# A change to a kernel

A Trainium2 kernel in raw Bass. Each change is traced through the code before it is run; then its result is given, and at the end why.

## The inputs

From the reference program:

~~~python
kernel_name = 'mk_decoder_postln_d1_seqx_r8_bb0b5a'
~~~

The reference program's inputs, by name, type and shape:

~~~text
x: float32 [16, 128, 128]
ctx_1024: float32 [16, 128, 128]
L0_attn_Wq: float32 [128, 128]
L0_attn_bq: float32 [128]
L0_attn_Wk: float32 [128, 128]
L0_attn_bk: float32 [128]
L0_attn_Wv: float32 [128, 128]
L0_attn_bv: float32 [128]
L0_attn_Wo: float32 [128, 128]
L0_attn_bo: float32 [128]
L0_attn_Weq: float32 [128, 128]
L0_attn_beq: float32 [128]
L0_attn_Wek: float32 [128, 128]
L0_attn_bek: float32 [128]
L0_attn_amp_w: float32 [16, 128]
L0_attn_amp_b: float32 [16]
L0_attn_ph_w: float32 [16, 128]
L0_attn_ph_b: float32 [16]
L0_attn_mix_w: float32 [16, 8, 8]
L0_attn_mix_b: float32 [16, 8]
L0_attn_ln_g: float32 [128]
L0_attn_ln_b: float32 [128]
L0_xattn_Wq: float32 [128, 128]
L0_xattn_bq: float32 [128]
L0_xattn_Wk: float32 [128, 128]
L0_xattn_bk: float32 [128]
L0_xattn_Wv: float32 [128, 128]
L0_xattn_bv: float32 [128]
L0_xattn_Wo: float32 [128, 128]
L0_xattn_bo: float32 [128]
L0_ffn_gate_w: float32 [16, 128]
L0_ffn_w1: float32 [16, 128, 64]
L0_ffn_w3: float32 [16, 128, 64]
L0_ffn_w2: float32 [16, 64, 128]
~~~

## The kernel

This version passes the check below. Parts that the changes do not touch are left out, as marked.

~~~python
import math
from contextlib import ExitStack
import concourse.bass as bass
from concourse import mybir
F32 = mybir.dt.float32
BF16 = mybir.dt.bfloat16
U8 = mybir.dt.uint8
ACT = mybir.ActivationFunctionType
ALU = mybir.AluOpType
AX = mybir.AxisListType
NB = 16
S = 128
D = 128
H = 16
HD = D // H
# ... lines 16 to 19 left out
SCALE = 1.0 / math.sqrt(HD)
ENT = 0.5
DECAY = 0.1
SUP = 0.3
GH = 4
NG = H // GH
# ... lines 26 to 33 stand in the diff
WQ, WEQ, WK, WEK, WV, WO, XQ, XK, XV, XO = range(10)
VSZ = 2 * D + 2 * H
class Batch:
    def __init__(self, pair, par):
        self.pair, self.par = pair, par
        self.n = pair * 2 + par
# ... lines 40 to 43 left out
    def live(self):
        return not isinstance(self.n, int) or 0 <= self.n < NB
def unit_back(b, g, lag):
    q = g - lag
    return b.back(-(q // NG)), q % NG
def build(nc, a, k, out):
    with ExitStack() as ctx:
        def sb(name, shape, dt=F32):
            return ctx.enter_context(nc.sbuf_tensor(name, shape, dt))
        def sem(name):
            return ctx.enter_context(nc.semaphore(name))
# ... lines 55 to 63 stand in the diff
        wn = sb("wn", [128, 10, D])
        gates_n = sb("gates_n", [48, D])
        bias_rows = sb("bias_rows", [7, D])
        bias_perm = sb("bias_perm", [7, D])
        mix_n = sb("mix_n", [128, HD])
        mix_bd_n = sb("mix_bd_n", [128, H, HD])
        mix_bd = sb("mix_bd", [128, D])
        bv_cols = sb("bv_cols", [128, 128])
        wqk1 = sb("wqk1", [128, 2, 2, HD, H])
# ... lines 73 to 76 left out
        bias_t = sb("bias_t", [128, 8])
# ... lines 78 to 87 left out
        x_t = sb("x_t", [128, NB * S])
        c_t = sb("c_t", [128, NB * S])
# ... lines 90 to 93 left out
        ph_t = sb("ph_t", [128, 6, NB, H])
        coef = sb("coef", [128, 2, NB, H])
        minus_half = sb("minus_half", [128, NB])
        eps_col = sb("eps_col", [128, 1])
        waiter = sb("waiter", [128, 4])
        half_pi = sb("half_pi", [128, 1])
# ... lines 100 to 117 stand in the diff
        pvs = sb("pvs", [128, NG, S])
        rden = sb("rden", [128, H])
        attn_o = sb("attn_o", [128, D])
        attn_ot = sb("attn_ot", [128, D])
        res = sb("res", [128, D])
# ... lines 123 to 131 left out
        st = sb("st", [128, NB * S], BF16)
        scratch = stk[0][:].rearrange("p a h u t -> p (a h u t)").bitcast(F32)
# ... lines 134 to 144 left out
        bank = [ctx.enter_context(nc.psum_tensor(f"bank{i}", [128, 512], F32)) for i in range(8)]
# ... lines 146 to 152 left out
        in_feat = sem("in_feat")
# ... lines 154 to 156 left out
        pool_const = sem("pool_const")
        pe_set = sem("pe_set")
        dve_set = sem("dve_set")
        act_set = sem("act_set")
        gate_step = sem("gate_step")
# ... lines 162 to 170 stand in the diff
                self.proj_ev = sem(f"proj_ev{n}")
                self.ent_ev = sem(f"ent_ev{n}")
                self.high = sem(f"high{n}")
                self.rest = sem(f"rest{n}")
                self.mid = sem(f"mid{n}")
                self.low = sem(f"low{n}")
                self.spilled = [sem(f"spilled{n}{p}") for p in range(2)]
                self.stacked = [sem(f"stacked{n}{p}") for p in range(2)]
                self.scores = sem(f"scores{n}")
                self.picked = sem(f"picked{n}")
                self.maxed = sem(f"maxed{n}")
                self.shifted = sem(f"shifted{n}")
                self.exped = sem(f"exped{n}")
                self.turned = sem(f"turned{n}")
                self.turned_ev = sem(f"turned_ev{n}")
                self.v_ready = sem(f"v_ready{n}")
                self.v_step = sem(f"v_step{n}")
                self.pv = sem(f"pv{n}")
                self.pv_ev = sem(f"pv_ev{n}")
                self.o_tok = sem(f"o_tok{n}")
                self.normed = sem(f"normed{n}")
                self.norm_step = sem(f"norm_step{n}")
                self.o_t = sem(f"o_t{n}")
                self.o_t_ev = sem(f"o_t_ev{n}")
                self.o_out = sem(f"o_out{n}")
# ... lines 196 to 203 stand in the diff
        x1_out = sem("x1_out")
        v2_mm = sem("v2_mm")
        v2_ready = sem("v2_ready")
        xb2 = sem("xb2")
        turn2 = sem("turn2")
# ... lines 209 to 221 left out
        ftail = sem("ftail")
        fst = sem("fst")
        inner_g = sem("inner_g")
        frs = sem("frs")
        FT = 10
# ... lines 227 to 233 stand in the diff
        block = ctx.enter_context(nc.Block())
        @block.sync
        def _(sp):
            sp.dma_start(ident[:], k["ident"]).then_inc(in_const, 16)
            def load_x(c, done):
                sp.dma_start(x_tok[:, 4 * c:4 * c + 4, :],
# ... lines 240 to 242 left out
            for i, n in enumerate(names):
                sp.dma_start(wn[:, i, :], a[n]).then_inc(in_qk if i < 4 else in_w, 16)
# ... lines 245 to 248 left out
            for c in range(4):
                sp.dma_start(c_tok[:, 4 * c:4 * c + 4, :],
                             a["ctx_1024"][4 * c:4 * c + 4].rearrange("b t d -> t b d")).then_inc(in_c, 16)
            sp.dma_start(sel_f[:], k["sel"].rearrange("p (c m) -> p c m", c=KC)).then_inc(in_ffn, 16)
            sp.dma_start(w1[:].rearrange("p (e i) -> p e i", e=NE),
                         a["L0_ffn_w1"].rearrange("e h i -> h e i")).then_inc(in_ffn, 16)
            sp.dma_start(w3[:].rearrange("p (e i) -> p e i", e=NE),
                         a["L0_ffn_w3"].rearrange("e h i -> h e i")).then_inc(in_ffn, 16)
# ... lines 257 to 282 stand in the diff
                        sp.dma_start(dst[(at + r) * n:(at + r + 1) * n, 0, :], src[0, part]
                                     ).then_inc(L.stacked[b.par], 16)
                    sp.dma_start(dst[at * n:(at + reps) * n, 1, :],
                                 src[1, 0:reps].rearrange("c r x -> (c r) x")
                                 ).then_inc(L.stacked[b.par], 16)
            def attention(L):
                def pair(p):
                    for par in range(2):
# ... lines 291 to 298 stand in the diff
                with sp.Fori(1, NB // 2 - 1) as p:
                    pair(p)
                pair(NB // 2 - 1)
            attention(L1)
            attention(L2)
            with sp.Fori(0, NCH) as c:
                sp.wait_ge(ftail, c * FT + FT)
                sp.dma_start(out[bass.ds(c * 4, 4)].rearrange("b t d -> t b d"), fout[:]).then_inc(stored, 16)
            sp.wait_ge(stored, 16 * NCH)
        @block.gpsimd
        def _(pool):
            def rows(dst, src):
                n = src.shape[0]
                pool.dma_start(dst, src.unsqueeze(0).broadcast_to([128, n])).then_inc(in_rows, 16)
            for r, n in enumerate(("L0_attn_bq", "L0_attn_beq", "L0_attn_bk", "L0_attn_bek", "L0_xattn_bq",
                                   "L0_xattn_bk", "L0_attn_bv")):
                pool.dma_start(bias_rows[r:r + 1, :], a[n].unsqueeze(0)).then_inc(in_bias, 16)
            rows(row_in[:, 0:D], a["L0_attn_bv"])
            rows(row_in[:, D:2 * D], a["L0_attn_mix_b"].rearrange("h o -> (h o)"))
            rows(row_in[:, 2 * D:2 * D + H], a["L0_attn_amp_b"])
            rows(row_in[:, 2 * D + H:VSZ], a["L0_attn_ph_b"])
            rows(bo1[:], a["L0_attn_bo"])
            rows(ln_g[:], a["L0_attn_ln_g"])
# ... lines 322 to 327 stand in the diff
                pool.memset(vmix[p][:, :, 1, :], 1.0)
            def remainder(L, b):
                pool.wait_ge(L.high, b.n + 1)
                if not isinstance(b.n, int) or b.n >= 1:
                    pool.wait_ge(L.low, b.n)
                pool.tensor_tensor(rest[:, :, L.kinds, :], pf[:, :, L.kinds, :], parts[b.par][:, :, 0, L.kinds, :],
                                   ALU.subtract).then_inc(L.rest, 1)
            def lowest(L, b):
                pool.wait_ge(L.mid, b.n + 1)
                with nc.allow_low_precision(reason="the third of three parts"):
                    pool.tensor_tensor(parts[b.par][:, :, 2, L.kinds, :], rest[:, :, L.kinds, :],
                                       parts[b.par][:, :, 1, L.kinds, :], ALU.subtract).then_inc(L.low, 1)
            def mix_values(b):
                if isinstance(b.n, int) and b.n == 0:
                    pool.wait_ge(gate_step, 12)
                if not isinstance(b.n, int) or b.n >= 2:
                    pool.wait_ge(L1.pv, NG * b.n - NG)
                row = vsz[:, bass.ds(b.n, 1), :].rearrange("p b n -> p (b n)")
                val = row[:, 0:D]
                sup = row[:, D:2 * D].rearrange("p (h f) -> p h f", f=HD)
                c1 = coef[:, 0, bass.ds(b.n, 1), :].rearrange("p b h -> p (b h)").unsqueeze(2)
                c2 = coef[:, 1, bass.ds(b.n, 1), :].rearrange("p b h -> p (b h)").unsqueeze(2)
                ma = mixa[:].rearrange("p (h f) -> p h f", f=HD)
                mb = mixb[:].rearrange("p (h f) -> p h f", f=HD)
                pool.tensor_tensor(ma, sup, c1.broadcast_to([128, H, HD]), ALU.mult).then_inc(L1.v_step, 1)
                pool.tensor_tensor(mb[:, :, 1:HD], sup[:, :, 0:HD - 1], c2.broadcast_to([128, H, HD - 1]),
                                   ALU.mult).then_inc(L1.v_step, 1)
                pool.tensor_tensor(mb[:, :, 0:1], sup[:, :, HD - 1:HD], c2, ALU.mult).then_inc(L1.v_step, 1)
                pool.wait_ge(L1.v_step, b.n * 4 + 3)
                pool.tensor_tensor(mixc[:], mixa[:], mixb[:], ALU.add).then_inc(L1.v_step, 1)
                pool.wait_ge(L1.v_step, b.n * 4 + 4)
                pool.tensor_tensor(vmix[b.par][:, :, 0, :], mixc[:].rearrange("p (h f) -> p h f", f=HD),
                                   val.rearrange("p (h f) -> p h f", f=HD), ALU.add).then_inc(L1.v_ready, 1)
            def inverse_root(b, which, step):
                pool.wait_ge(L1.tail, b.n * TAIL1 + step)
                if not isinstance(b.n, int) or which == 1 or b.n >= 1:
                    pool.wait_ge(L1.rstd, b.n * 2 + which)
                pool.tensor_tensor(veps[:, 0:1], mv[:, which, 1:2], eps_col[:, 0:1], ALU.add).then_inc(L1.var_eps, 1)
# ... lines 366 to 368 left out
            def power(L, b, which, step, per, steps):
                pool.wait_ge(L.tail, b.n * steps + step)
# ... lines 371 to 395 left out
            pool.tensor_tensor(xb_all[:], x_tok[:], bo1[:].unsqueeze(1).broadcast_to([128, NB, D]),
                               ALU.add).then_inc(pool_set, 1)
            pool.tensor_tensor(xl_all[:], x_tok[:], ln_b[:].unsqueeze(1).broadcast_to([128, NB, D]),
                               ALU.add).then_inc(pool_set, 1)
# ... lines 400 to 405 left out
            def residual_bias(lo, hi):
                pool.wait_ge(x1_out, hi)
                pool.tensor_tensor(xb_all[:, lo:hi, :], x1[:, lo:hi, :],
                                   bo2[:].unsqueeze(1).broadcast_to([128, hi - lo, D]), ALU.add).then_inc(xb2, 1)
# ... lines 410 to 419 left out
            def values2(b):
                if isinstance(b.n, int) and b.n < 2:
                    pool.wait_ge(L1.pv, NG * NB)
                    pool.wait_ge(v2_ready, 4)
                else:
                    pool.wait_ge(L2.pv, NG * b.n - NG)
                pool.tensor_copy(vmix[b.par][:, :, 0, :],
                                 v2_all[:, bass.ds(b.n, 1), :].rearrange("p b (h f) -> p (b h) f", f=HD)
# ... lines 428 to 458 left out
        def _(pe):
            def project(L, b, decayed):
                if not isinstance(b.n, int) or b.n >= 1:
                    pe.wait_ge(L.proj_ev, b.n * 2)
                    if decayed:
                        pe.wait_ge(L.ent_ev, b.n * 2)
                xt = x_t[:, bass.ds(b.n * S, S)]
                if decayed:
                    for side in range(2):
                        for ent in range(2):
                            m = pe.matmul(bank[6][:, 256 * side + 128 * ent:256 * side + 128 * ent + 128],
                                          wqk1[:, side, ent, :, :].rearrange("p f h -> p (f h)"),
                                          xt, start=True, stop=True)
                else:
                    pe.matmul(bank[6][:, 0:128], xw_t[:, 0, :], xt, start=True, stop=True)
                    m = pe.matmul(bank[6][:, 128:256], xw_t[:, 1, :], c_t[:, bass.ds(b.n * S, S)],
                                  start=True, stop=True)
                m.then_inc(L.proj_done, 1)
            def score(L, b, g, decayed):
                u = b.n * NG + g
                if g == 0:
                    pe.wait_ge(L.stacked[b.par], b.pair * L.stack_step + L.stack_step)
                if not isinstance(u, int) or u >= 2:
                    pe.wait_ge(L.exped, u - 1)
                ops = stk[b.par][:, :, :, 0, :] if decayed else stk2[b.par]
                for j in range(GH):
                    m = pe.matmul(bank[g % 2][:, 128 * j:128 * j + 128], ops[:, 0, GH * g + j, :],
                                  ops[:, 1, GH * g + j, :], start=(j == 0), stop=True,
                                  skip_group_check=True)
                if decayed:
                    if not isinstance(u, int) or u >= 1:
                        pe.wait_ge(L.picked, u)
                    for j in range(GH):
                        m = pe.matmul(bank[2][:, 128 * j:128 * j + 128], stk[b.par][:, 0, GH * g + j, 1, :],
                                      stk[b.par][:, 1, GH * g + j, 1, :], start=True, stop=True)
                m.then_inc(L.scores, 1)
            def subtract_max(L, b, g):
                u = b.n * NG + g
                pe.wait_ge(L.maxed, u + 1)
                pe.matmul(bank[g % 2][:].rearrange("p (h t) -> p h t", h=GH), neg_ident[:],
                          shift[:, g % 2, :].unsqueeze(2).broadcast_to([128, GH, S]),
                          start=False, stop=True, skip_group_check=True).then_inc(L.shifted, 1)
            def turn(L, b, g):
                u = b.n * NG + g
                pe.wait_ge(L.exped, u + 1)
                if not isinstance(u, int) or u >= 1:
                    pe.wait_ge(L.turned_ev, u)
                for j in range(GH):
                    t = pe.transpose(bank[3][:, 128 * j:128 * j + 128], prob[g % 2][:, j, :], ident[:])
                t.then_inc(L.turned, 1)
            def weigh(L, b, g):
                u = b.n * NG + g
                pe.wait_ge(L.turned_ev, u + 1)
                if g == 0:
                    pe.wait_ge(L.v_ready, b.n + 1)
                    if not isinstance(b.n, int) or b.n >= 2:
                        pe.wait_ge(L.pv_ev, b.n - 1)
                for j in range(GH):
# ... lines 517 to 535 left out
            def slot(L, p, par, decayed, w, steps):
                bb = Batch(p, par)
                for g in range(NG):
# ... lines 539 to 551 left out
                    if g == (2 if decayed else 1) and bb.back(3).live:
                        out_product(L, bb.back(3), w)
            def pair(L, p, decayed, w, steps):
                for par in range(2):
                    slot(L, p, par, decayed, w, steps)
            def attention(L, decayed, w, steps, after_second, before_last, before_end):
                pair(L, 1, decayed, w, steps)
                after_second()
                with pe.Fori(2, 6) as p:
                    pair(L, p, decayed, w, steps)
                pair(L, 6, decayed, w, steps)
                if L is L2:
                    route_first()
                pair(L, 7, decayed, w, steps)
                before_last()
                pair(L, 8, decayed, w, steps)
# ... lines 568 to 573 left out
            pe.wait_ge(dve_set, DV_BIAS)
# ... lines 575 to 582 left out
            pe.wait_ge(dve_set, DV_QK)
# ... lines 584 to 594 left out
            pe.wait_ge(dve_set, DV_MIX)
# ... lines 596 to 599 left out
            pe.wait_ge(dve_set, DV_SUP)
# ... lines 601 to 609 left out
            pe.wait_ge(dve_set, DV_WALL)
            pe.wait_ge(act_set, 4)
            for b in range(NB):
                if b >= 4:
                    pe.wait_ge(dve_set, DV_WALL + b - 3)
# ... lines 615 to 620 left out
            def turn_chunk(x, c, to, done):
                for j in range(4):
                    t = pe.transpose(bank[to][:, 128 * j:128 * j + 128], x[:, 4 * c + j, :], ident[:])
                t.then_inc(done, 1)
            def project_first():
                pe.wait_ge(L1.proj_ev, 2 * NB)
                pe.wait_ge(L1.ent_ev, 2 * NB)
# ... lines 628 to 634 left out
            def project_second():
                project(L2, Batch(0, 1), False)
                pe.wait_ge(L1.picked, NG * NB)
                values2(0)
                pe.wait_ge(L1.exped, NG * NB)
# ... lines 640 to 652 left out
            def logits(lo, hi, to):
                for b in range(lo, hi):
                    m = pe.matmul(bank[to][:, NE * (b - lo):NE * (b - lo) + NE], x_t[:, 128 * b:128 * b + 128],
                                  gate_t[:], start=True, stop=True)
                m.then_inc(route_mm, 1)
            def turn_shares(half, to):
                pe.wait_ge(route, (half + 1) * RT_S3)
                for j in range(NB // 2):
                    t = pe.transpose(bank[to][0:48, 64 * j:64 * j + 64].bitcast(BF16),
# ... lines 662 to 681 left out
            pe.wait_ge(L2.exped, NG * NB)
            pe.wait_ge(L2.turned_ev, NG * NB)
# ... lines 684 to 687 left out
            def up(c, kk):
                u = c * KC + kk
                late = not isinstance(u, int) or u >= 2
                xt = x_t[:, bass.ds(c * TC, TC)]
# ... lines 692 to 700 left out
                pe.matmul(bank[4 + kk % 2][:], sel[:, kk, :], st[:, bass.ds(c * TC, TC)], start=True, stop=True
                          ).then_inc(up_mm, 1)
            def down_product(c, kk):
                u = c * KC + kk
                pe.wait_ge(glu_s, u + 1)
                if kk == 0 and (not isinstance(c, int) or c >= 1):
# ... lines 707 to 712 left out
            def chunk(c):
                for kk in range(KC):
# ... lines 715 to 717 left out
                    elif not isinstance(c, int) or c >= 1:
                        down_product(c - 1, KC - 1)
                    if isinstance(c, int):
# ... lines 721 to 736 left out
            chunk(1)
            pe.wait_ge(route_ev, 2)
            with pe.Fori(2, NCH) as c:
                chunk(c)
# ... lines 741 to 748 stand in the diff
                act.dma_start(gates_n[16 * r:16 * r + 16, :], a[n]).then_inc(in_small, 16)
            def take_projection(L, b, decayed):
                act.wait_ge(L.proj_done, b.n + 1)
                if not isinstance(b.n, int) or b.n >= 1:
                    act.wait_ge(L.rest, b.n)
                layer = 0 if decayed else 1
                at = 256 if decayed else 128
                act.activation(pf[:, 0, 0, :], bank[6][:, 0:128], ACT.Identity, bias=bias_q[:, layer:layer + 1],
                               scale=SCALE).then_inc(L.proj_ev, 1)
                col = 2 if decayed else 5
                act.activation(pf[:, 1, 0, :], bank[6][:, at:at + 128], ACT.Identity,
                               bias=bias_t[:, col:col + 1]).then_inc(L.proj_ev, 1)
            def high(L, b, decayed):
                act.wait_ge(L.proj_ev, b.n * 2 + 2)
                if decayed:
                    act.wait_ge(L.ent_ev, b.n * 2 + 2)
                if not isinstance(b.n, int) or b.n >= 2:
                    act.wait_ge(L.spilled[b.par], b.pair * L.spill_step)
                act.copy(parts[b.par][:, :, 0, L.kinds, :], pf[:, :, L.kinds, :]).then_inc(L.high, 1)
            def middle(L, b):
                act.wait_ge(L.rest, b.n + 1)
                act.copy(parts[b.par][:, :, 1, L.kinds, :], rest[:, :, L.kinds, :]).then_inc(L.mid, 1)
            def exponent(L, b, g):
                u = b.n * NG + g
                act.wait_ge(L.shifted, u + 1)
                if not isinstance(u, int) or u >= 2:
                    act.wait_ge(L.turned, u - 1)
                elif L is L2:
                    act.wait_ge(L1.turned, NG * NB)
                act.activation(prob[g % 2][:].rearrange("p h t -> p (h t)"), bank[g % 2][:], ACT.Exp
                               ).then_inc(L.exped, 1)
            def take_turned(L, b, g):
                u = b.n * NG + g
                act.wait_ge(L.turned, u + 1)
                if not isinstance(u, int) or u >= 2:
                    act.wait_ge(L.pv, u - 1)
                elif L is L2:
                    act.wait_ge(L1.pv, NG * NB)
                act.copy(prob_t[g % 2][:].rearrange("p h t -> p (h t)"), bank[3][:]).then_inc(L.turned_ev, 1)
            def take_pv(L, b):
                act.wait_ge(L.pv, b.n * NG + NG)
                if not isinstance(b.n, int) or b.n >= 1:
                    act.wait_ge(L.o_tok, b.n)
                elif L is L2:
                    act.wait_ge(L1.o_tok, NB)
                act.copy(pvs[:].rearrange("p g t -> p (g t)"), bank[4 + b.par][:]).then_inc(L.pv_ev, 1)
            def take_out(L, b):
                act.wait_ge(L.o_t, b.n + 1)
                if not isinstance(b.n, int) or b.n >= 1:
                    act.wait_ge(L.o_out, b.n)
                elif L is L2:
                    act.wait_ge(L1.o_out, NB)
                act.copy(attn_ot[:], bank[7][:, 0:128]).then_inc(L.o_t_ev, 1)
            def slot(L, p, par, decayed):
                bb = Batch(p, par)
                for g in range(NG):
                    if g == 2 and bb.back(-3).live:
                        take_projection(L, bb.back(-3), decayed)
# ... lines 807 to 811 left out
                    if g == 3 and bb.back(-3).live:
                        high(L, bb.back(-3), decayed)
# ... lines 814 to 817 left out
                    if L is L2 and isinstance(p, int) and (p, par, g) == (7, 0, 0):
                        route_exponent(0, NB // 2, 2)
                    if g == (1 if decayed else 0) and bb.back(3).live:
                        take_out(L, bb.back(3))
            def pair(L, p, decayed):
                for par in range(2):
                    slot(L, p, par, decayed)
            def attention(L, decayed, after_second, before_last, before_end):
                pair(L, 1, decayed)
                after_second()
                with act.Fori(2, 6) as p:
                    pair(L, p, decayed)
                pair(L, 6, decayed)
                if L is L2:
                    route_first()
                pair(L, 7, decayed)
                before_last()
                pair(L, 8, decayed)
# ... lines 836 to 843 left out
            act.wait_ge(dve_set, DV_COLS)
# ... lines 845 to 856 left out
            act.wait_ge(dve_set, DV_WALL + NB)
            act.activation(ph_t[:, 0], vsz[:, :, 2 * D:2 * D + H], ACT.Tanh, scale=0.5).then_inc(gate_step, 1)
            act.activation(ph_t[:, 1], vsz[:, :, 2 * D + H:VSZ], ACT.Tanh).then_inc(gate_step, 1)
            act.wait_ge(gate_step, 2)
            act.activation(ph_t[:, 3], ph_t[:, 1], ACT.Abs, scale=math.pi / 2).then_inc(gate_step, 1)
            act.activation(ph_t[:, 2], ph_t[:, 1], ACT.Sin, scale=math.pi / 2).then_inc(gate_step, 1)
            act.wait_ge(gate_step, 4)
            act.activation(ph_t[:, 4], ph_t[:, 3], ACT.Sin, scale=-1.0, bias=half_pi[:, 0:1]).then_inc(gate_step, 1)
# ... lines 865 to 872 left out
            def take_x1():
                for c in range(3):
                    take_chunk(c, 6, turn1, turn1_ev)
                act.wait_ge(L1.rest, NB)
                for p in range(2):
                    act.wait_ge(L1.spilled[p], NB // 2 * L1.spill_step)
# ... lines 879 to 900 left out
            def gate(c, kk):
                u = c * KC + kk
                act.wait_ge(gate_mm, u + 1)
                if not isinstance(u, int) or u >= 2:
# ... lines 905 to 921 left out
        def _(dve):
            made = [0]
            def step(ins):
                made[0] += 1
                ins.then_inc(dve_set, 1)
                return made[0]
            def after(n):
                dve.wait_ge(dve_set, n)
            def carry(n=0):
                dve.memset(waiter[:, n:n + 1], 0.0)
            def entangled(b):
                dve.wait_ge(L1.proj_ev, b.n * 2 + 2)
# ... lines 934 to 946 stand in the diff
                                     bias_rows[:].rearrange("r (h f) -> r f h", f=HD)))
            assert n == DV_BIAS
            dve.wait_ge(pe_set, PE_QK)
            for i in range(4):
                n = step(dve.tensor_copy(wqk1[:, i // 2, i % 2, :, :],
                                         bank[0][:, 128 * i:128 * i + 128].rearrange("p (h f) -> p f h", f=HD)))
            assert n == DV_QK
            dve.wait_ge(pe_set, PE_BIAS)
            step(dve.tensor_copy(bias_t[:, 0:6], bank[3][:, 128:134]))
            n = step(dve.tensor_copy(bias_t[:, 6:7], bank[3][:, 141:142]))
            after(n)
            step(dve.tensor_scalar(bias_q[:, 0:1], bias_t[:, 0:1], SCALE, None, ALU.mult))
            n = step(dve.tensor_scalar(bias_q[:, 1:2], bias_t[:, 4:5], SCALE, None, ALU.mult))
            assert n == DV_COLS
            dve.wait_ge(in_small, 5 * 16)
            n = step(dve.tensor_tensor(mix_bd_n[:], mix_n[:].unsqueeze(1).broadcast_to([128, H, HD]),
                                       head_mask[:].unsqueeze(2).broadcast_to([128, H, HD]), ALU.mult))
            assert n == DV_MIX
            step(dve.memset(st[:], 0.0))
# ... lines 966 to 978 stand in the diff
            for i in range(2):
                step(dve.tensor_copy(xw_t[:, i, :].rearrange("p (f h) -> p f h", h=H),
                                     bank[1][:, 256 + 128 * i:384 + 128 * i].rearrange("p (h f) -> p f h", f=HD)))
            dve.wait_ge(pe_set, PE_W)
            step(dve.tensor_copy(xw_t[:, 2:4, :].rearrange("p a n -> p (a n)"), bank[2][:, 0:256]))
            step(dve.tensor_copy(wall[:, 2 * D:VSZ], bank[2][:, 256:288]))
            step(dve.tensor_copy(gate_t[:], bank[2][:, 288:304]))
            dve.wait_ge(pe_set, PE_MIX)
            n = step(dve.tensor_copy(mix_bd[:], bank[3][:, 0:128]))
            assert n == DV_SUP
            entangled(Batch(0, 1))
            dve.wait_ge(in_rows, 9 * 16)
            step(dve.tensor_copy(row_bias[:, 0:D], row_in[:, 0:D]))
            step(dve.tensor_copy(row_bias[:, 2 * D:VSZ], row_in[:, 2 * D:VSZ]))
            dve.wait_ge(pe_set, PE_SUP)
            step(dve.tensor_copy(wall[:, D:2 * D], bank[0][:, 0:128]))
            n = step(dve.tensor_tensor(row_bias[:, D:2 * D], bank[0][:, 128:256], row_in[:, D:2 * D], ALU.add))
            assert n == DV_WALL
            entangled(Batch(1, 0))
            after(n)
            for b in range(NB):
                dve.wait_ge(pe_set, PE_VSZ + b + 1)
                n = step(dve.tensor_tensor(vsz[:, b, :], bank[b % 4][:, 0:VSZ], row_bias[:], ALU.add))
# ... lines 1002 to 1004 left out
            for p in range(2):
                n = step(dve.memset(bank[4 + p][:], 0.0))
            assert n == DV_END
            def mixing_factors():
                dve.wait_ge(gate_step, 5)
                dve.tensor_scalar(ph_t[:, 5], ph_t[:, 0], SUP / 2, SUP / 2, ALU.mult, ALU.add).then_inc(gate_step, 1)
                dve.tensor_tensor(ph_t[:, 3], ph_t[:, 2], ph_t[:, 2], ALU.mult).then_inc(gate_step, 1)
                dve.wait_ge(gate_step, 7)
                dve.tensor_tensor(ph_t[:, 4], ph_t[:, 2], ph_t[:, 4], ALU.mult).then_inc(gate_step, 1)
                dve.tensor_scalar(ph_t[:, 3], ph_t[:, 3], -2.0, 1.0, ALU.mult, ALU.add).then_inc(gate_step, 1)
                dve.wait_ge(gate_step, 9)
                dve.tensor_tensor(ph_t[:, 1], ph_t[:, 4], ph_t[:, 5], ALU.mult).then_inc(gate_step, 1)
                dve.tensor_tensor(coef[:, 0], ph_t[:, 3], ph_t[:, 5], ALU.mult).then_inc(gate_step, 1)
                dve.wait_ge(gate_step, 11)
                dve.tensor_scalar(coef[:, 1], ph_t[:, 1], 2.0, None, ALU.mult).then_inc(gate_step, 1)
# ... lines 1020 to 1029 stand in the diff
                    dve.wait_ge(L.picked, u + 1)
                else:
                    dve.wait_ge(L.scores, u + 1)
                if not isinstance(u, int) or u >= 2:
# ... lines 1034 to 1039 stand in the diff
            def divide(L, b):
                dve.wait_ge(L.o_tok, b.n + 1)
                o = bank[7][:].rearrange("p (h r) -> p h r", r=32)
                dve.reciprocal(rden[:], o[:, :, HD:HD + 1].rearrange("p h r -> p (h r)")).then_inc(L.norm_step, 1)
                dve.wait_ge(L.norm_step, b.n + 1)
                if not isinstance(b.n, int) or b.n >= 1:
# ... lines 1046 to 1048 left out
                dve.tensor_tensor(attn_o[:].rearrange("p (h f) -> p h f", f=HD), o[:, :, 0:HD],
                                  rden[:].unsqueeze(2).broadcast_to([128, H, HD]), ALU.mult).then_inc(L.normed, 1)
            def moments(L, b, which, src, steps, first):
                dve.wait_ge(L.tail, b.n * steps + first)
                dve.bn_stats(stats[:, which, :], src).then_inc(L.tail, 1)
                dve.wait_ge(L.tail, b.n * steps + first + 1)
                carry()
                dve.bn_aggr(mv[:, which, :], stats[:, which, :]).then_inc(L.tail, 1)
                dve.wait_ge(L.tail, b.n * steps + first + 2)
                dve.tensor_scalar(veps[:, which:which + 1], mv[:, which, 1:2], EPS, None, ALU.add
                                  ).then_inc(L.tail, 1)
            def residual(L, b, steps):
                dve.wait_ge(L.o_out, b.n + 1)
                if not isinstance(b.n, int) or b.n >= 1:
                    dve.wait_ge(L.tail, b.n * steps)
                dve.tensor_tensor(res[:], bank[7][:, 128:256],
                                  xb_all[:, bass.ds(b.n, 1), :].rearrange("p b n -> p (b n)"),
                                  ALU.add).then_inc(L.tail, 1)
                moments(L, b, 0, res[:], steps, 1)
            def norm_out(L, b, which, src, dst, steps, need):
                dve.wait_ge(L.rstd, need)
                dve.tensor_scalar(dst[:, bass.ds(b.n, 1), :].rearrange("p b n -> p (b n)"), src,
                                  mv[:, which, 0:1], rstd[:, which:which + 1],
                                  ALU.subtract, ALU.mult).then_inc(L.tail, 1)
            def mean_var(b, which, step):
                dve.wait_ge(L1.tail, b.n * TAIL1 + step)
                carry(2)
                dve.bn_aggr(mv[:, which, :], stats[:, which, :]).then_inc(L1.tail, 1)
            def add_residual(b):
                dve.wait_ge(L1.o_out, b.n + 1)
                dve.tensor_tensor(res[:], bank[7][:, 128:256],
                                  xb_all[:, bass.ds(b.n, 1), :].rearrange("p b n -> p (b n)"),
                                  ALU.add).then_inc(L1.tail, 1)
# ... lines 1082 to 1084 left out
            def centre(b):
                dve.wait_ge(L1.tail, b.n * TAIL1 + 3)
                dve.scalar_tensor_tensor(res[:], res[:], mv[:, 0, 0:1], ln_g[:], ALU.subtract, ALU.mult
                                         ).then_inc(L1.tail, 1)
            def scale_add(b):
                dve.wait_ge(L1.tail, b.n * TAIL1 + 4)
                dve.wait_ge(L1.rstd, b.n * 2 + 1)
                dve.scalar_tensor_tensor(res2[:], res[:], rstd[:, 0:1],
                                         xl_all[:, bass.ds(b.n, 1), :].rearrange("p b n -> p (b n)"),
                                         ALU.mult, ALU.add).then_inc(L1.tail, 1)
# ... lines 1095 to 1097 left out
            def norm_x1(b):
                dve.wait_ge(L1.rstd, b.n * 2 + 2)
                dve.tensor_scalar(x1[:, bass.ds(b.n, 1), :].rearrange("p b n -> p (b n)"), res2[:],
                                  mv[:, 1, 0:1], rstd[:, 1:2], ALU.subtract, ALU.mult).then_inc(x1_out, 1)
            def sums_reciprocal(b):
                dve.wait_ge(L1.o_tok, b.n + 1)
                o = bank[7][:].rearrange("p (h r) -> p h r", r=32)
                dve.reciprocal(rden[:], o[:, :, HD:HD + 1].rearrange("p h r -> p (h r)")).then_inc(L1.norm_step, 1)
            def normalise(b):
                o = bank[7][:].rearrange("p (h r) -> p h r", r=32)
                dve.wait_ge(L1.norm_step, b.n + 1)
                if not isinstance(b.n, int) or b.n >= 1:
                    dve.wait_ge(L1.o_t, b.n)
                dve.tensor_tensor(attn_o[:].rearrange("p (h f) -> p h f", f=HD), o[:, :, 0:HD],
                                  rden[:].unsqueeze(2).broadcast_to([128, H, HD]), ALU.mult).then_inc(L1.normed, 1)
            def slot1(p, par):
                bb = Batch(p, par)
                b, b3, b4, ahead = bb.back(1), bb.back(3), bb.back(4), bb.back(-3)
                for g in range(NG):
# ... lines 1117 to 1128 left out
                    if isinstance(p, int) and (p, par, g) == (0, 1, 0):
# ... lines 1130 to 1161 left out
            def slot2(p, par):
                bb = Batch(p, par)
                for g in range(NG):
# ... lines 1165 to 1167 left out
                    if isinstance(p, int) and p < 2:
                        last_x1(NG * (2 * p + par) + g)
# ... lines 1170 to 1173 left out
                    if g == 3 and bb.back(3).live:
                        c = bb.back(3)
                        norm_out(L2, c, 0, res[:], x2, TAIL2, c.n + 1)
                    if isinstance(p, int) and p == 7:
                        route_stage(NG * par + g, 0, NB // 2, 2)
# ... lines 1179 to 1184 stand in the diff
            with dve.Fori(2, 6) as p:
# ... lines 1186 to 1196 stand in the diff
                                  bank[V_BANK[c]][:].rearrange("p (b n) -> p b n", b=4),
                                  bv2[:].unsqueeze(1).broadcast_to([128, 4, D]), ALU.add).then_inc(v2_ready, 1)
            for c in range(3):
                values(c)
            slot1(9, 0)
# ... lines 1202 to 1207 left out
            def route_stage(n, lo, hi, at):
                def by_expert(t):
                    return t.unsqueeze(2).broadcast_to([128, hi - lo, NE])
# ... lines 1211 to 1217 left out
                elif n == 1:
# ... lines 1219 to 1222 left out
                    fourth = r8[:, lo:hi, TOPK - 1:TOPK].broadcast_to([128, hi - lo, NE])
                    rstep(dve.tensor_tensor(r[2], r[1], fourth, ALU.is_gt))
                    rstep(dve.tensor_tensor(r[3], r[1], fourth, ALU.is_equal))
                elif n == 2:
                    rstep(dve.tensor_reduce(q[1], r[2], AX.X, ALU.add))
                    rstep(dve.tensor_scalar(q[2], q[1], -1.0, float(TOPK), ALU.mult, ALU.add))
# ... lines 1229 to 1235 left out
                elif n == 5:
                    rstep(dve.tensor_tensor(r[6], r[6], r[3], ALU.mult))
                    rstep(dve.tensor_tensor(r[6], r[6], r[2], ALU.add))
                    rstep(dve.tensor_tensor(r[6], r[6], r[1], ALU.mult))
                elif n == 6:
                    rstep(dve.tensor_reduce(q[3], r[6], AX.X, ALU.add))
                    rstep(dve.reciprocal(q[3], q[3]))
                    rstep(dve.tensor_tensor(r[7], r[6], by_expert(q[3]), ALU.mult))
# ... lines 1244 to 1249 left out
            def scan(r, src, sh, dst):
                rstep(dve.tensor_copy(r[dst][:, :, 0:sh], r[src][:, :, 0:sh]))
                rstep(dve.tensor_tensor(r[dst][:, :, sh:NE], r[src][:, :, sh:NE], r[src][:, :, 0:NE - sh], ALU.add))
# ... lines 1253 to 1266 left out
            def glu_step(c, kk):
# ... lines 1268 to 1270 left out
                dve.tensor_tensor(h1[kk % 2], bank[2 + kk % 2][:], sg[kk % 2], ALU.mult).then_inc(glu, 1)
                dve.wait_ge(glu, u + 1)
                if not isinstance(u, int) or u >= 2:
                    dve.wait_ge(down, u - 1)
                dve.tensor_tensor(actt[kk % 2], bank[4 + kk % 2][:], h1[kk % 2], ALU.mult).then_inc(glu_s, 1)
            def finish(c, part):
                at = c * FT
                if part == 0:
                    dve.wait_ge(down, c * KC + KC)
                    dve.tensor_tensor(fres[:], bank[6][:].rearrange("p (b n) -> p b n", b=4),
                                      x2[:, bass.ds(c * 4, 4), :], ALU.add).then_inc(ftail, 1)
# ... lines 1282 to 1285 left out
                    carry()
# ... lines 1287 to 1289 left out
                    dve.tensor_scalar(fveps[:], fmv[:, :, 1], EPS, None, ALU.add).then_inc(ftail, 1)
                else:
                    dve.wait_ge(frs, c + 1)
                    if not isinstance(c, int) or c >= 1:
                        dve.wait_ge(stored, c * 16)
                    for t in range(4):
                        dve.tensor_scalar(fout[:, t, :], fres[:, t, :], fmv[:, t, 0:1], frstd[:, t:t + 1],
                                          ALU.subtract, ALU.mult).then_inc(ftail, 1)
            def chunk(c):
                for kk in range(KC):
                    glu_step(c, kk)
                    if kk in (1, 3) and (not isinstance(c, int) or c >= 1):
                        finish(c - 1, kk // 2)
                    if isinstance(c, int) and (c, kk) in ROUTE_AT:
# ... lines 1304 to 1309 left out
            finish(NCH - 1, 1)
_OUTS = [((NB, S, D), "float32")]
def kernel(**inputs):
    import numpy as _np
# ... lines 1314 to 1325 stand in the diff
        for e in range(2):
            for part in range(3):
# ... lines 1328 to 1335 stand in the diff
    nc = _bacc.Bacc("TRN2", target_bir_lowering=False, num_devices=1)
    arrays, args, kargs = {}, {}, {}
    for name in inputs:
        v = _np.ascontiguousarray(inputs[name])
        arrays[f"in_{name}_dram"] = v
        args[name] = nc.dram_tensor(f"in_{name}_dram", v.shape, _mybir.dt.from_np(v.dtype), kind="ExternalInput").ap()
    for name, v in consts.items():
        v = _np.ascontiguousarray(v.astype(_np.float32))
        arrays[f"const_{name}_dram"] = v
        kargs[name] = nc.dram_tensor(f"const_{name}_dram", v.shape, _mybir.dt.from_np(v.dtype), kind="ExternalInput").ap()
    outs = []
    for i, (shape, dtype) in enumerate(_OUTS):
        outs.append(nc.dram_tensor(f"out_{i}_dram", shape, _mybir.dt.from_np(_np.dtype(dtype)), kind="ExternalOutput").ap())
# ... lines 1349 to 1351 left out
~~~

## The check

Each version is built for the chip and then run in the instruction-level simulator with its race detector on. The run must end, and the outputs must be finite and agree with the reference within bounds. A version can fail by a data race, a semaphore race, a deadlock, NaN or inf, wrong values, a read of memory that it has not written, or a refusal by the build. The simulator fills memory that was never written with NaN and refuses most reads of bytes that still belong to an earlier tile. The race detector takes semaphore waits and drains, with what follows from them, as order. Queue order serves between TensorE's matmuls and transposes, except in the row-tile case below; on another engine it does not order a compute instruction's write after an earlier compute instruction's read, whatever the distance. It also counts as data races, when nothing orders them, two engines on one PSUM bank and 32-partition quadrant, reads included; two matmuls from different row tiles of one tiling mode into one bank and quadrant; and two Pool instructions in which different Q7 cores both read or both write the same 16 partitions, the cores being counted from each operand's start partition. A wait on an engine's compute instruction covers its earlier compute instructions. Most reads of SBUF or PSUM bytes last written under another tensor's name are refused, padding included.

## Change 1, to the kernel above

~~~diff
--- before.py
+++ after.py
@@ -26,8 +26,7 @@
 Q_PART = (0, 0, 0, 1, 1, 2)
 K_PART = (0, 1, 2, 0, 1, 0)
 NP = len(Q_PART)
-R1 = NP * 2 * HD
-R2 = NP * HD
+R = NP * HD
 KC = NE * INTER // 128
 TC = 512
 NCH = NB * S // TC
@@ -55,9 +54,7 @@
         ident = sb("ident", [128, 128])
         neg_ident = sb("neg_ident", [128, 128], BF16)
         ident_bf = sb("ident_bf", [128, 128], BF16)
-        feat = sb("feat", [128, 2, 2, S])
-        upper_f = sb("upper_f", [128, S])
-        upper = sb("upper", [128, S], U8)
+        decay = sb("decay", [128, S])
         head_mask = sb("head_mask", [128, H])
         sel_f = sb("sel_f", [128, KC, 128])
         sel = sb("sel", [128, KC, 128], BF16)
@@ -100,18 +97,19 @@
         w1 = sb("w1", [128, NE * INTER])
         w3 = sb("w3", [128, NE * INTER])
         w2 = sb("w2", [128, KC, D])
-        pf = sb("pf", [128, 2, 3, S])
-        rest = sb("rest", [128, 2, 3, S])
-        parts = [sb(f"parts{p}", [128, 2, 3, 3, S], BF16) for p in range(2)]
+        pf = sb("pf", [128, 2, 2, S])
+        rest = sb("rest", [128, 2, 2, S])
+        parts = [sb(f"parts{p}", [128, 2, 3, 2, S], BF16) for p in range(2)]
         stk = [sb(f"stk{p}", [128, 2, H, 2, S], BF16) for p in range(2)]
         stk2 = [stk[p][:].rearrange("p a h u t -> p a (h u t)")[:, :, 0:H * S].rearrange("p a (h t) -> p a h t", t=S)
                 for p in range(2)]
-        scr1 = nc.dram_tensor("parts1_dram", (NB, 2, 3, 2, 128, 2, S), BF16, kind="Internal").ap()
+        scr1 = nc.dram_tensor("parts1_dram", (NB, 2, 3, 128, 2, S), BF16, kind="Internal").ap()
         scr2 = nc.dram_tensor("parts2_dram", (NB, 2, 3, 128, S), BF16, kind="Internal").ap()
         vmix = [sb(f"vmix{p}", [128, H, 2, HD]) for p in range(2)]
         mixa = sb("mixa", [128, D])
         mixb = sb("mixb", [128, D])
         mixc = sb("mixc", [128, D])
+        decayed_e = sb("decayed_e", [128, 2, GH, S])
         shift = sb("shift", [128, 2, GH], BF16)
         prob = [sb(f"prob{p}", [128, GH, S]) for p in range(2)]
         prob_t = [sb(f"prob_t{p}", [128, GH, S]) for p in range(2)]
@@ -162,9 +160,8 @@
         pool_set = sem("pool_set")
         stored = sem("stored")
         class Layer:
-            def __init__(self, n, kinds, rows, spills):
+            def __init__(self, n, kinds, spills):
                 self.kinds = kinds
-                self.rows = rows
                 self.stack_step = 16 * 9
                 self.spill_step = 16 * spills
                 self.proj_done = sem(f"proj_done{n}")
@@ -196,8 +193,8 @@
                 self.tail = sem(f"tail{n}")
                 self.var_eps = sem(f"var_eps{n}")
                 self.rstd = sem(f"rstd{n}")
-        L1, L2 = Layer(1, slice(0, 3), R1, 3), Layer(2, slice(0, 1), R2, 1)
-        zeroed = sem("zeroed")
+        L1, L2 = Layer(1, slice(0, 2), 1), Layer(2, slice(0, 1), 1)
+        zeroed = [sem("zeroed0"), sem("zeroed1")]
         TAIL1, TAIL2 = 7, 5
         turn1 = sem("turn1")
         turn1_ev = sem("turn1_ev")
@@ -227,7 +224,7 @@
         PE_QK, PE_BIAS, PE_W, PE_MIX, PE_SUP, PE_C, PE_VSZ = 1, 2, 5, 6, 10, 10, 14
         PE_V2 = PE_VSZ + NB
         PE_X = (3, 7, 8, 9)
-        DV_BIAS, DV_QK, DV_COLS, DV_MIX, DV_SUP, DV_WALL = 2, 6, 10, 11, 25, 29
+        DV_BIAS, DV_QK, DV_COLS, DV_MIX, DV_SUP, DV_WALL = 2, 6, 10, 11, 24, 28
         DV_END = DV_WALL + NB + 2
         X_BANK, C_BANK, V_BANK = (4, 5, 7, 4), (5, 7, 4, 5), (2, 0, 1, 2)
         RT_S3 = 27
@@ -257,26 +254,24 @@
             sp.dma_start(w2[:], a["L0_ffn_w2"].rearrange("(c e) i h -> (e i) c h", e=2)).then_inc(in_ffn, 16)
             def spill(L, b):
                 sp.wait_ge(L.low, b.n + 1)
-                plain = parts[b.par][:, :, :, 0, :].rearrange("p a c t -> p (a c) t")
                 if L is L1:
-                    to = scr1[bass.ds(b.n, 1)].rearrange("b a c k p u t -> k p (b a c) u t")
-                    for tri in range(2):
-                        sp.dma_start(to[0, :, :, tri, :], plain).then_inc(L.spilled[b.par], 16)
-                    sp.dma_start(to[1], parts[b.par][:, :, :, 1:3, :].rearrange("p a c u t -> p (a c) u t")
+                    sp.dma_start(scr1[bass.ds(b.n, 1)].rearrange("b a c p u t -> p (b a c) u t"),
+                                 parts[b.par][:].rearrange("p a c u t -> p (a c) u t")).then_inc(L.spilled[b.par], 16)
+                else:
+                    sp.dma_start(scr2[bass.ds(b.n, 1)].rearrange("b a c p t -> p (b a c) t"),
+                                 parts[b.par][:, :, :, 0, :].rearrange("p a c t -> p (a c) t")
                                  ).then_inc(L.spilled[b.par], 16)
-                else:
-                    sp.dma_start(scr2[bass.ds(b.n, 1)].rearrange("b a c p t -> p (b a c) t"), plain).then_inc(L.spilled[b.par], 16)
             def stack(L, b):
                 sp.wait_ge(L.spilled[b.par], b.pair * L.spill_step + L.spill_step)
                 if not isinstance(b.n, int) or b.n >= 2:
                     sp.wait_ge(L.scores, NG * b.n - NG)
                 if L is L1:
-                    src = scr1[bass.ds(b.n, 1)].rearrange("b a c k (f h) u t -> a (b c) (k f) (h u t)", h=H)
+                    src = scr1[bass.ds(b.n, 1)].rearrange("b a c (f h) u t -> a (b c) f (h u t)", h=H)
                     dst = stk[b.par][:].rearrange("p a h u t -> p a (h u t)")
                 else:
                     src = scr2[bass.ds(b.n, 1)].rearrange("b a c (f h) t -> a (b c) f (h t)", h=H)
                     dst = stk2[b.par].rearrange("p a h t -> p a (h t)")
-                n = L.rows // NP
+                n = HD
                 for at, reps in ((0, 3), (3, 2), (5, 1)):
                     part = Q_PART[at]
                     for r in range(reps):
@@ -291,8 +286,8 @@
                         b = Batch(p, par)
                         if b.back(-1).live:
                             spill(L, b.back(-1))
-                        if isinstance(p, int) and p == 0:
-                            sp.wait_ge(zeroed, par + 1 if L is L1 else par + 3)
+                        if isinstance(p, int) and p == 0 and L is L1:
+                            sp.wait_ge(zeroed[par], 1)
                         stack(L, b)
                 spill(L, Batch(0, 0))
                 pair(0)
@@ -322,6 +317,7 @@
             rows(ln_b[:], a["L0_attn_ln_b"])
             rows(bv2[:], a["L0_xattn_bv"])
             rows(bo2[:], a["L0_xattn_bo"])
+            pool.memset(stk[1][:].rearrange("p a h u t -> p (a h u t)").bitcast(F32), 0.0).then_inc(zeroed[1], 1)
             pool.memset(minus_half[:], -0.5)
             pool.memset(eps_col[:], EPS)
             for p in range(2):
@@ -741,8 +737,7 @@
             down_product(NCH - 1, KC - 1)
         @block.scalar
         def _(act):
-            act.dma_start(feat[:].rearrange("p a b t -> p (a b t)"), k["feat"]).then_inc(in_feat, 16)
-            act.dma_start(upper_f[:], k["upper"]).then_inc(in_feat, 16)
+            act.dma_start(decay[:], k["decay"]).then_inc(in_feat, 16)
             act.dma_start(mix_n[:], a["L0_attn_mix_w"].rearrange("h o d -> (h o) d")).then_inc(in_small, 16)
             act.dma_start(head_mask[:], k["head_mask"]).then_inc(in_small, 16)
             for r, n in enumerate(("L0_attn_amp_w", "L0_attn_ph_w", "L0_ffn_gate_w")):
@@ -934,13 +929,11 @@
                 if not isinstance(b.n, int) or b.n >= 1:
                     dve.wait_ge(L1.rest, b.n)
                 dve.memset(waiter[:, 1:2], 0.0)
-                for side in range(2):
-                    dve.scalar_tensor_tensor(
-                        pf[:, side, 1:3, :],
-                        bank[6][:, 256 * side + 128:256 * side + 256].unsqueeze(1).broadcast_to([128, 2, S]),
-                        bias_t[:, 2 * side + 1:2 * side + 2], feat[:, side, :, :], ALU.add, ALU.mult
-                        ).then_inc(L1.ent_ev, 1)
-            dve.memset(stk[0][R1:128], 0.0).then_inc(zeroed, 1)
+                dve.tensor_scalar(pf[:, 0, 1, :], bank[6][:, 128:256], bias_t[:, 1:2], SCALE * ENT, ALU.add, ALU.mult
+                                  ).then_inc(L1.ent_ev, 1)
+                dve.tensor_scalar(pf[:, 1, 1, :], bank[6][:, 384:512], bias_t[:, 3:4], None, ALU.add
+                                  ).then_inc(L1.ent_ev, 1)
+            dve.memset(stk[0][:].rearrange("p a h u t -> p (a h u t)").bitcast(F32), 0.0).then_inc(zeroed[0], 1)
             step(dve.memset(half_pi[:], math.pi / 2))
             dve.wait_ge(in_bias, 7 * 16)
             n = step(dve.tensor_copy(bias_perm[:].rearrange("r (f h) -> r f h", h=H),
@@ -966,13 +959,10 @@
             n = step(dve.memset(bv_cols[:], 1.0))
             after(n)
             step(dve.tensor_scalar(bv_cols[:], bv_cols[:], bias_t[:, 6:7], None, ALU.mult))
-            dve.wait_ge(in_feat, 2 * 16)
             entangled(Batch(0, 0))
             dve.wait_ge(in_const, 16)
             step(dve.tensor_scalar(neg_ident[:], ident[:], -1.0, None, ALU.mult))
             step(dve.tensor_copy(ident_bf[:], ident[:]))
-            step(dve.tensor_copy(upper[:], upper_f[:]))
-            dve.memset(stk[1][R1:128], 0.0).then_inc(zeroed, 1)
             dve.wait_ge(pe_set, PE_W - 1)
             step(dve.tensor_copy(wall[:, 0:D], bank[1][:, 0:128]))
             step(dve.tensor_copy(wo_t[:], bank[1][:, 128:256]))
@@ -1020,10 +1010,11 @@
             def pick(L, b, g):
                 u = b.n * NG + g
                 dve.wait_ge(L.scores, u + 1)
+                if not isinstance(u, int) or u >= 2:
+                    dve.wait_ge(L.maxed, u - 1)
                 carry()
-                dve.copy_predicated(bank[g % 2][:].rearrange("p (h t) -> p h t", h=GH),
-                                    upper[:].unsqueeze(1).broadcast_to([128, GH, S]),
-                                    bank[2][:].rearrange("p (h t) -> p h t", h=GH)).then_inc(L.picked, 1)
+                dve.tensor_tensor(decayed_e[:, g % 2], bank[2][:].rearrange("p (h t) -> p h t", h=GH),
+                                  decay[:].unsqueeze(1).broadcast_to([128, GH, S]), ALU.mult).then_inc(L.picked, 1)
             def maximum(L, b, g, decayed):
                 u = b.n * NG + g
                 if decayed:
@@ -1034,6 +1025,16 @@
                     dve.wait_ge(L.shifted, u - 1)
                 elif L is L2:
                     dve.wait_ge(L1.shifted, NG * NB)
+                if decayed:
+                    carry(3)
+                    with nc.allow_low_precision(reason="the shift cancels"):
+                        for j in range(GH):
+                            m = dve.tensor_tensor_reduce(
+                                out=bank[g % 2][:, 128 * j:128 * j + 128], in0=bank[g % 2][:, 128 * j:128 * j + 128],
+                                in1=decayed_e[:, g % 2, j, :], scale=1.0, scalar=-3.0e38, op0=ALU.add, op1=ALU.max,
+                                accum_out=shift[:, g % 2, j:j + 1])
+                    m.then_inc(L.maxed, 1)
+                    return
                 with nc.allow_low_precision(reason="the shift cancels"):
                     dve.tensor_reduce(shift[:, g % 2, :], bank[g % 2][:].rearrange("p (h t) -> p h t", h=GH),
                                       AX.X, ALU.max).then_inc(L.maxed, 1)
@@ -1179,6 +1180,7 @@
             def pair2(p):
                 for par in range(2):
                     slot2(p, par)
+            dve.wait_ge(in_feat, 16)
             slot1(0, 1)
             dve.wait_ge(pool_set, 2)
             pair1(1)
@@ -1186,11 +1188,7 @@
                 pair1(p)
             pair1(6)
             pair1(7)
-            dve.wait_ge(L1.scores, NG * NB - NG)
-            dve.memset(stk2[0], 0.0).then_inc(zeroed, 1)
             pair1(8)
-            dve.wait_ge(L1.scores, NG * NB)
-            dve.memset(stk2[1], 0.0).then_inc(zeroed, 1)
             def values(c):
                 dve.wait_ge(v2_mm, c + 1)
                 dve.tensor_tensor(v2_all[:, 4 * c:4 * c + 4, :],
@@ -1314,12 +1312,7 @@
     import concourse.bacc as _bacc
     from concourse import mybir as _mybir
     from concourse.bass_utils import run_bass_kernel_spmd as _run
-    pos = _np.arange(S, dtype=_np.float64) - (S - 1) / 2
-    feat = _np.zeros((128, 2, 2, S))
-    for side, sign in ((0, -1.0), (1, 1.0)):
-        for tri, way in ((0, 1.0), (1, -1.0)):
-            feat[:, side, tri, :] = _np.exp(sign * way * DECAY * pos)
-    feat[:, 0] *= SCALE * ENT
+    pos = _np.arange(S, dtype=_np.float64)
     p = _np.arange(128)
     sel = _np.zeros((128, KC, 128))
     for c in range(KC):
@@ -1328,8 +1321,7 @@
                 sel[NE * part + 2 * c + e, c, INTER * e:INTER * e + INTER] = 1.0
     consts = {
         "ident": _np.eye(128),
-        "feat": feat.reshape(128, -1),
-        "upper": (p[None, :] > p[:, None]),
+        "decay": _np.exp(-DECAY * _np.abs(pos[:, None] - pos[None, :])),
         "head_mask": (p[:, None] // HD == _np.arange(H)[None, :]),
         "sel": sel.reshape(128, -1),
     }
~~~

### Trace

1. Hunks in order.
- R1/R2 become R.
- feat, upper_f and upper are replaced by decay [128,128].
- pf, rest and parts drop from 3 kinds to 2; scr1 loses its k axis; decayed_e [128,2,4,128] is added.
- Layer loses rows; L1 has kinds 0:2 and 1 spill.
- zeroed becomes two semaphores.
- DV_SUP is 24 and DV_WALL 28.
- spill and stack are reshaped; the zeroed wait is for L1 only.
- Pool zeroes stk[1]; ACT loads decay.
- entangled becomes two tensor_scalar; DVE zeroes all of stk[0].
- The in_feat wait moves; the upper step and the stk[1] memset go.
- pick becomes a multiply; maximum becomes four tensor_tensor_reduce.
- The two memsets between the layers go; the host constants change.

2. Space. Per partition, out go feat 2048, upper_f 512, upper 128, pf 1024, rest 1024 and parts 3072, in all 7808 bytes. In come decay 512 and decayed_e 4096, in all 4608. The total shrinks.

3. Spill. The L1 source is `parts[b.par][:]`, [128,2,3,2,128], seen as p, 6, u, t. The target `"b a c p u t -> p (b a c) u t"` has the same shape, 128 by 6 by 2 by 128. One DMA gives 16, and spill_step is 16*1. Batch 0 brings spilled[0] to 16, batch 2 to 32. `act.wait_ge(L.spilled[b.par], b.pair * L.spill_step)` for batch 2 asks 16, the end of batch 0's spill. Counts agree.

4. Stack. src is [2, 3, f=8, 4096] and n = 8. For (at, reps) = (0,3), (3,2), (5,1) the Q side has 3+2+1 DMAs and the K side 3, so 9, matching 16*9. Destination rows are 0:24, 24:40 and 40:48. For `(c r) x` the c stride is 128*256 elements and the f stride 16*256; 8 f steps make one c step, so the merge is regular. Rows 48:128 must be zero.

5. Zeros in L1. DVE writes all of stk[0] and increments zeroed[0]; Pool writes all of stk[1] and increments zeroed[1]. SP does `sp.wait_ge(zeroed[par], 1)` at p == 0 before each stack. One increment per semaphore, one source each: no ambiguity. Both memsets start at partition 0 and cover 4096 fp32 words, the whole 16 KiB. Later stacks of a buffer follow the first through SP's own waits.

6. Score meaning. bank[g%2] takes u=0, plain q·k; bank[2] takes u=1. entangled writes side 0 as (bank6[128:256] + bias) * SCALE*ENT and side 1 as bank6[384:512] + bias, the same columns as 256*side+128 before. The old factor products gave exp(∓DECAY(i−j)) per triangle, selected by upper, thus exp(-DECAY*|i-j|), which is now the decay table. The old u=1 matrix included the plain part in both triangles; now the plain part is added once from bank[g%2]. Values agree, and the table is symmetric, so orientation is harmless.

7. pick. It waits scores u+1, which covers PE's bank[2] matmuls and the earlier bank[g%2] ones. Its write of decayed_e[g%2] follows the read by unit u-2: `dve.wait_ge(L.maxed, u - 1)`. For u=2 it asks maxed 1, the increment of unit 0; for u=63 it asks 62, that of unit 61. Could this deadlock? PE's score(u) waits exped u-1, which already needs maximum(u-2), so the wait adds no cycle. PE overwrites bank[2] for u+1 only after picked u+1, and picked comes from the instruction that reads bank[2]. NG is 4, so g%2 alternates across batches.

8. maximum. It waits picked u+1, hence decayed_e is complete and PE's plain scores are visible through scores. For u ≥ 2 shifted u-1 guards shift[:, g%2] against PE's read. in0 is PSUM, in1 SBUF fp32, one PSUM input; the output is fp32 in PSUM in place, element for element; accum_out is bf16 in SBUF inside allow_low_precision. The four j touch disjoint columns. Only the last increments maxed, and a wait on it covers the earlier three. `carry(3)` is the last column of waiter [128,4]. scale 1.0 and start -3.0e38 with add then max give the row maximum and keep the sum as output.

9. Does subtract_max still accumulate? score starts bank[g%2] with start only at j==0 and writes all four column ranges, so every has_written bit is set. By the Trainium skill's PSUM page VectorE writes leave the bits alone, so start=False adds -max to the DVE-written sums. PE waits maxed u+1 and ACT waits shifted, so no two engines meet on the bank.

10. Constants. dve_set count: half_pi 1, bias_perm 2, wqk1 6, bias_t 8, bias_q 10, mix 11, st 12, bv_cols 13 and 14, neg_ident 15, ident_bf 16, wall 17, wo_t 18, xw_t 20, xw_t 21, wall 22, gate_t 23, mix_bd 24. DV_SUP is right. Four more give 28. The waits use the names, so they move with them.

11. decay. One DMA gives in_feat 16; `dve.wait_ge(in_feat, 16)` stands before slot1(0, 1), the first slot1 call and the first place that can pick. Entangled no longer reads a feature table. bias_t is complete before entangled through `after(n)`.

12. The removed memsets between layers. Are zeros still there for L2? L1 and L2 both write rows 0:48 only, and stk2 is a sub-range of the same rows, so 48:128 keep zero unless scratch (stk[0]) is written meanwhile; its users are left out.

13. The removed waits on L1.scores are the harder point: stack(L2, b) for b = 0, 1 has no score wait of its own. What orders its write after PE's L1 reads? For b=1: spilled comes from low, from rest, from high, from proj_ev, from PE's `project(L2, Batch(0, 1), False)` in project_second. Right after it PE does `pe.wait_ge(L1.picked, NG * NB)`, which can be met only if all 64 units were already issued, so that project follows every L1 score and stk[1] is safe.

14. For b=0 the L2 project must follow batch 14's scores. Its call site is left out. The shape is `pair(7); before_last(); pair(8)`: DVE picks back(1), so slot 15 holds batch 14, before before_last. The old `dve.wait_ge(L1.scores, NG * NB - NG)` before pair1(8) fits the same placement. The L2 input also needs x1 turned back into x_t for chunks 0 to 2, that is batches up to 11, which is late in L1. So the chain reaches SP behind batch 14's reads, as far as printed lines show.

15. Weighing. Shapes, counts and waits close. The riskiest access is the L2 stack write into stk[0] with no zeroed wait, held by the chain from PE's L2 projection through proj_ev, low and spilled. Second is the in-place PSUM tensor_tensor_reduce with a bf16 accumulator, legal by the printed rules. The forecast is a pass, the remaining doubt lying in the left-out placement of project_first and the uses of scratch.

Verdict before the run: it passes the check (chance of passing: 80 in 100).

### Result

The version passed the check. It also gave the right result on a Trainium2 chip.

## Why change 1 passed

A near version failed with a data race:

~~~text
RaceCondition: Single-core race (core 0)
WRITE(decayed_e) without proper synchronization with prior op READ(decayed_e) which is DVE instruction #81, but this WRITE is only synchronized with DVE instructions through #79.
Prior Instruction I-4860 : DVE TENSOR_TENSOR_REDUCE_ADD_MAX out=[dt.float32@bank1_set:[[512, 128], [1, 128]], dt.bfloat16@shift_set+4:[[8, 128], [1, 1]]] in=[dt.float32@bank1_set:[[512, 128], [1, 128]], dt.float32@decayed_e_set:[[512, 128], [1, 128]], -300000000000000000000000000000000000000, 1] isa_opcode=174 verify=True op_name=TENSOR_TENSOR_REDUCE_ADD_MAX rd1_en=True subdim=0 shape=CustomDveShape.TTSS imm2=0.0 row=1 perf_max=0 stateful=False 
[cut]
~~~

From that version to this one:

~~~diff
--- before.py
+++ after.py
@@ -110,5 +110,5 @@
         mixb = sb("mixb", [128, D])
         mixc = sb("mixc", [128, D])
-        decayed_e = sb("decayed_e", [128, GH, S])
+        decayed_e = sb("decayed_e", [128, 2, GH, S])
         shift = sb("shift", [128, 2, GH], BF16)
         prob = [sb(f"prob{p}", [128, GH, S]) for p in range(2)]
@@ -1011,6 +1011,8 @@
                 u = b.n * NG + g
                 dve.wait_ge(L.scores, u + 1)
+                if not isinstance(u, int) or u >= 2:
+                    dve.wait_ge(L.maxed, u - 1)
                 carry()
-                dve.tensor_tensor(decayed_e[:], bank[2][:].rearrange("p (h t) -> p h t", h=GH),
+                dve.tensor_tensor(decayed_e[:, g % 2], bank[2][:].rearrange("p (h t) -> p h t", h=GH),
                                   decay[:].unsqueeze(1).broadcast_to([128, GH, S]), ALU.mult).then_inc(L.picked, 1)
             def maximum(L, b, g, decayed):
@@ -1030,5 +1032,5 @@
                             m = dve.tensor_tensor_reduce(
                                 out=bank[g % 2][:, 128 * j:128 * j + 128], in0=bank[g % 2][:, 128 * j:128 * j + 128],
-                                in1=decayed_e[:, j, :], scale=1.0, scalar=-3.0e38, op0=ALU.add, op1=ALU.max,
+                                in1=decayed_e[:, g % 2, j, :], scale=1.0, scalar=-3.0e38, op0=ALU.add, op1=ALU.max,
                                 accum_out=shift[:, g % 2, j:j + 1])
                     m.then_inc(L.maxed, 1)
~~~

The easiest place to break is the new `decayed_e`. `pick` writes it and `maximum` reads it, both on DVE, where queue order does not order a write after an earlier read. That rule comes from the check's text.

`decayed_e[:, g % 2]` makes the previous reader of the same half unit u-2, and `dve.wait_ge(L.maxed, u - 1)` waits for exactly that unit's last reduce. The count is 1 at u=2 and 62 at u=63. `scores` reaches the same point through `exped`, `shifted` and `maxed`, so the second half does the main work and the wait states the order directly.

The near version had one `decayed_e[:]` and no such wait. There the previous reader is unit u-1, which `scores` does not cover: PE's score for u waits for `exped` u-1, which is unit u-2, and for `picked` u, which is the pick of unit u-1 and comes before that unit's reduces. The message names the read as I-4860, on `bank1_set` and `shift_set+4`, so the j=0 reduce of an odd g. It is DVE instruction #81, while the write is synchronized only through #79. The write is likely the next unit's `pick`; the message does not print it.

Two halves without the wait: not run.

The trace in hindsight. Step 7 decided it: it pairs the write of a half with the read by unit u-2 and recounts `maxed` 1 and 62, both right. It also shows that `exped` already needs maximum(u-2).

The byte totals 7808 and 4608, the nine stack DMAs, and 24 and 28 for `DV_SUP` and `DV_WALL` recount the same.

Step 15 ranks the L2 write into `stk[0]` as riskiest; the near version's run points to `decayed_e` instead. Step 12 (uses of `scratch`) and step 14 (placement of the first L2 projection) rested on left-out lines. The pass settles both for the simulator, and the right chip result agrees.

To carry over. When a Vector instruction starts filling an SBUF buffer that a later Vector instruction reads each iteration, find which unit last read the same bytes and check that a semaphore wait before the refill reaches that unit. With one buffer it is the previous unit, with two the one before that.
